# A change to a kernel

A Trainium2 kernel in raw Bass. Each change is traced through the code before it is run; then its result is given, and at the end why.

## The inputs

From the reference program:

~~~python
kernel_name = 'mk_cond_resid_d1_seqx_r2_6b83ad'
~~~

The reference program's inputs, by name, type and shape:

~~~text
x: float32 [16, 512, 512]
itok_BxS_0_999: int32 [16, 512]
itok_BxS_0_4: int32 [16, 512]
cond_512: float32 [16, 256]
cond_64: float32 [16, 64]
fside_Bx32_0: float32 [16, 32]
mask_BxS_ik0: int32 [16, 512]
L0_cond_pw_g: float32 [500, 512]
L0_cond_pw_b: float32 [500, 512]
L0_cond_cp_g: float32 [5, 512]
L0_cond_cp_b: float32 [5, 512]
L0_cond_tm_g: float32 [5, 512]
L0_cond_tm_b: float32 [5, 512]
L0_cond_ms_g: float32 [3, 512]
L0_cond_ms_b: float32 [3, 512]
L0_cond_mem_W1: float32 [256, 512]
L0_cond_mem_b1: float32 [512]
L0_cond_mem_W2: float32 [512, 512]
L0_cond_mem_b2: float32 [512]
L0_cond_mem_g: float32 [512]
L0_cond_mem_be: float32 [512]
L0_cond_noi_W1: float32 [64, 512]
L0_cond_noi_b1: float32 [512]
L0_cond_noi_W2: float32 [512, 512]
L0_cond_noi_b2: float32 [512]
L0_cond_noi_g: float32 [512]
L0_cond_noi_be: float32 [512]
L0_cond_res_W1: float32 [32, 512]
L0_cond_res_b1: float32 [512]
L0_cond_res_W2: float32 [512, 512]
L0_cond_res_b2: float32 [512]
L0_cond_res_g: float32 [512]
L0_cond_res_be: float32 [512]
L0_cond_int_W1: float32 [3072, 512]
L0_cond_int_b1: float32 [512]
L0_cond_int_W2: float32 [512, 512]
L0_cond_int_b2: float32 [512]
L0_cond_int_g: float32 [512]
L0_cond_int_be: float32 [512]
L0_cond_aw: float32 [6]
~~~

## The kernel

This version passes the check below. Parts that the changes do not touch are left out, as marked.

~~~python
from contextlib import ExitStack
import numpy as np
import concourse.bass as bass
from concourse import mybir
from concourse.alu_op_type import AluOpType as ALU
BATCHES, TOKENS, D = 16, 512, 512
P = 128
TT = TOKENS // P
FT = D // P
KT = 4 * FT
PAIRS = KT // 2
SLOTS = 4
STAGE = 6
EPS = 1e-5
NETS = 3
NR = NETS * 32
# ... lines 17 to 23 left out
def build(nc, x, xT, ids, pid, small, small_at, tm_g, ms_g, rows, net_vecs, pw, cp, W1s, W2s, int_W1, int_W2, out):
# ... lines 25 to 29 left out
    stats_dram = nc.dram_tensor("token_stats", (2, P, 2 * TT), f32, kind="Internal").ap()
    with ExitStack() as ctx:
        def sb(name, shape, dt=f32):
            return ctx.enter_context(nc.sbuf_tensor(name, shape, dt))
        def sem(name):
            return ctx.enter_context(nc.semaphore(name))
# ... lines 36 to 38 left out
        xc = sb("xc", [P, FT, TOKENS])
        stats_bc = sb("stats_bc", [P, P, 2, TT])
        r_sb = sb("r_sb", [P, TT, D])
        cat_hi = sb("cat_hi", [P, SLOTS, 2, TOKENS], f32r)
        with ExitStack() as before:
            v_ring = before.enter_context(nc.sbuf_tensor("v_ring", [P, SLOTS, 2, TOKENS], f32))
        cat_lo = sb("cat_lo", [P, SLOTS, 2, TOKENS], f32r)
        with ExitStack() as prologue:
            def scratch(name, shape, dt=f32):
                return prologue.enter_context(nc.sbuf_tensor(name, shape, dt))
# ... lines 49 to 51 left out
            net_hidT = scratch("net_hidT", [P, NETS * FT, 32])
# ... lines 53 to 61 left out
        with ExitStack() as before:
            keep = before.enter_context(nc.sbuf_tensor("keep", [P, NETS * FT, D], f32))
# ... lines 64 to 72 left out
        scaled = sb("scaled", [P, TOKENS], f32r)
        ids_sb = sb("ids_sb", [P, TOKENS], i32)
# ... lines 75 to 84 left out
        xmv = sb("xmv", [P, TT, 2])
        xve = sb("xve", [P, TT])
        xrs = sb("xrs", [P, TT])
        x_pack = sb("x_pack", [P, 2, 2, TT])
        split = sb("split", [P, 2, TT])
# ... lines 90 to 97 left out
        frs = sb("frs", [P, TT])
        net_g = sb("net_g", [NR, D])
        nst = sb("nst", [P, 6])
        nmv = sb("nmv", [P, 2])
        nrs = sb("nrs", [P, 2])
        def part(name, *dims):
            at, n = small_at[name]
            v = small_sb[:, at:at + n]
            return v.rearrange("p (a b) -> p a b", b=dims[0]) if dims else v
        w_mix, ident, cls_val = part("aw"), part("identity"), part("class_of")
        b1_cols, ib1_cols = part("b1T"), part("ib1T")
        sT, shifts, fold = part("sT", BATCHES), part("shifts", 5), part("fold")
        stage = [r_sb[:, 0, :], r_sb[:, 1, :], stage_more[:, 0, :], stage_more[:, 1, :], r_sb[:, 2, :], r_sb[:, 3, :]]
        tab_raw = y_sb[:, 2:4, :]
        net_be = rows_bc[0:NR, 2, :]
        hid_ps = ctx.enter_context(nc.psum_tensor("hid_ps", [P, FT, D], f32))
# ... lines 114 to 119 stand in the diff
        net_rows_in = sem("net_rows_in")
        table_in = sem("table_in")
        tab_cleared = sem("tab_cleared")
        sum_in = [sem(f"sum_in{k}") for k in range(FT)]
        stage_in = [sem(f"stage_in{i}") for i in range(STAGE)]
        mod_in = [sem(f"mod_in{k}") for k in range(FT, KT)]
        pe_used = sem("pe_used")
        dve_used = sem("dve_used")
        act_used = sem("act_used")
        half_ready = sem("half_ready")
        cols_cleared = sem("cols_cleared")
        mix_max = sem("mix_max")
        mix_exp = sem("mix_exp")
        mix_ready = sem("mix_ready")
        dve_chain = sem("dve_chain")
        sum_begun = sem("sum_begun")
        sum_done = sem("sum_done")
        sum_hi_done = sem("sum_hi_done")
        sum_lo_done = sem("sum_lo_done")
# ... lines 139 to 150 left out
        batch_summed = sem("batch_summed")
        batch_rows = sem("batch_rows")
        batch_turned = sem("batch_turned")
        batch_bias_ready = sem("batch_bias_ready")
        x_in = sem("x_in")
        xT_in = sem("xT_in")
        ids_in = sem("ids_in")
        stats_out = sem("stats_out")
        stats_in = [sem(f"stats_in{i}") for i in range(2)]
        stored = [sem(f"stored{t}") for t in range(TT)]
        rows_in = [sem(f"rows_in{t}") for t in range(TT)]
        class_rows_in = [sem(f"class_rows_in{t}") for t in range(TT)]
        added = [sem(f"added{t}") for t in range(TT)]
        path_ready = sem("path_ready")
        class_ready = sem("class_ready")
        xve_done = sem("xve_done")
# ... lines 167 to 174 stand in the diff
        frs_done = sem("frs_done")
        xstat = sem("xstat")
        xaggr = sem("xaggr")
        x_lo_done = sem("x_lo_done")
        centred = sem("centred")
        onehot_ready = sem("onehot_ready")
        scaled_ready = sem("scaled_ready")
        v_done = sem("v_done")
        ts_lo_done = sem("ts_lo_done")
        h_lo_done = sem("h_lo_done")
        ymul = sem("ymul")
        yadd = sem("yadd")
        ystat = sem("ystat")
        yaggr = sem("yaggr")
        yscaled = sem("yscaled")
        hid_lo_done = sem("hid_lo_done")
# ... lines 191 to 209 left out
        def wait(eng, s, value):
            if not isinstance(value, int) or value > 0:
# ... lines 212 to 218 left out
        NETW2 = [add(W2s[n], k * P) for k in range(FT) for n in range(NETS)]
# ... lines 220 to 233 left out
            if n in DVE_TILES:
                eng.wait_ge(dve_used, count(DVE_TILES, n))
        def slot(n):
            return n % SLOTS
        block = ctx.enter_context(nc.Block())
        @block.sync
        def _(sp):
            def load_x(b):
                wait(sp, ymul, TT * b)
                sp.dma_start(x_sb[:, :, :], x_v[b]).then_inc(x_in, 16)
            def load_ids(b):
                wait(sp, onehot_ready, b)
                wait(sp, scaled_ready, b)
                sp.dma_start(ids_sb[:, :], ids[b]).then_inc(ids_in, 16)
            def load_xT(b):
# ... lines 249 to 255 stand in the diff
                wait(sp, centred, FT * b)
                wait(sp, scaled_ready, b)
                for v in range(2):
                    sp.dma_start(stats_bc[64 * v:64 * v + 64, :, :, :].rearrange("q p s t -> q (p s t)"),
                                 stats_dram[v].rearrange("p m -> (p m)").partition_broadcast(64)
                                 ).then_inc(stats_in[v], 16)
            def store(b, t):
                sp.wait_ge(added[t], 16 * (b + 1))
                sp.dma_start(out_v[b][:, t, :], r_sb[:, t, :]).then_inc(stored[t], 16)
            def stage_load(n):
                src, rows_in_tile = tiles[n]
                if n >= STAGE:
                    released(sp, n - STAGE)
                sp.dma_start(stage[n % STAGE][0:rows_in_tile, :], src).then_inc(stage_in[n % STAGE], 16)
            def mod_load(i):
                kind, f = ORDER[i]
                row = SOURCE[kind] * D + f * P
                sp.dma_start(w1_raw[:, i, :], int_W1[row:row + P, :]).then_inc(mod_in[i - FT], 16)
            sp.dma_start(small_sb[:, :], small).then_inc(small_in, 16)
            load_x(0)
            load_xT(0)
            sp.wait_ge(tab_cleared, 1)
            for base in (HI, LO, AGAIN):
                sp.dma_start(tab_raw[base:base + 5, 0, :], tm_g).then_inc(table_in, 16)
                sp.dma_start(tab_raw[base + SCL:base + SCL + 3, 1, :], ms_g).then_inc(table_in, 16)
            for k in range(FT):
                for j in range(NETS):
                    row = (2 + j) * D + k * P
                    sp.dma_start(keep[:, NETS * k + j, :], int_W1[row:row + P, :]).then_inc(sum_in[k], 16)
                if k == 1:
                    load_ids(0)
                    sp.dma_start(row_ids[:, :], pid).then_inc(row_ids_in, 16)
# ... lines 288 to 295 left out
            for i, v in enumerate((net_b2[:, :], net_g[:, :], net_be)):
                sp.dma_start(v, net_vecs[:, i, :]).then_inc(net_rows_in, 16)
# ... lines 298 to 308 left out
            def chunk(b, first=False, last=False):
                if not (first or last):
# ... lines 311 to 313 left out
                if not first:
# ... lines 315 to 317 left out
                if first:
                    sp.wait_ge(batch_rows, 1)
                    sp.dma_start(rows_bc[:, :, :], rows.partition_broadcast(P)).then_inc(rows_bc_in, 16)
                if not first:
                    for t in range(1, TT):
                        store(b - 1, t)
            chunk(0, first=True)
            chunk(1)
            with sp.Fori(0, BATCHES - 3) as i:
                chunk(i + 2)
            chunk(BATCHES - 1, last=True)
            for t in range(TT):
                sp.wait_ge(out_ready, TT * (BATCHES - 1) + t + 1)
                sp.dma_start(out_v[BATCHES - 1][:, t, :], r_sb[:, t, :]).then_inc(stored[t], 16)
            for t in range(TT):
                sp.wait_ge(stored[t], 16 * BATCHES)
        @block.gpsimd
        def _(pool):
            def rstd(stat_sem, stat_count, ve, ve_sem, rs, rs_sem, mv, cols, nth):
                pool.wait_ge(stat_sem, stat_count)
                pool.tensor_tensor(ve[:, cols], mv[:, cols, 1], eps_col[:, cols], ALU.add).then_inc(ve_sem, 1)
                pool.wait_ge(ve_sem, nth)
# ... lines 340 to 346 stand in the diff
                if isinstance(b, int) and b == 0:
                    return
                pool.nop(nofuse=True)
                pool.tensor_copy(x_pack[:, 0, 0, :], xmv[:, :, 0]).then_inc(x_packed, 1)
# ... lines 351 to 371 stand in the diff
                pool.nop(nofuse=True)
                pool.tensor_copy(path_now[:, :], row_ids[:, bass.ds(b * 2 * TT, TT)]).then_inc(path_ready, 1)
                pool.wait_ge(path_ready, b + 1)
                pool.nop(nofuse=True)
            def class_ids(b):
                for t in range(TT):
                    wait(pool, class_rows_in[t], 16 * b)
                pool.nop(nofuse=True)
                pool.tensor_copy(class_now[:, :], row_ids[:, bass.ds(b * 2 * TT + TT, TT)]).then_inc(class_ready, 1)
                pool.wait_ge(class_ready, b + 1)
                pool.nop(nofuse=True)
            def gather(b, t):
                wait(pool, yscaled, TT * (b - 1) + t + 1)
                pool.nop(nofuse=True)
                pool.indirect_dma_start(pw_rows[:, t, :], None, pw[:, :],
                                        bass.IndirectOffsetOnAxis(ap=path_now[:, t:t + 1], axis=0)
                                        ).then_inc(rows_in[t], 16)
            def gather_class(b, t):
                pool.wait_ge(ymul, TT * b + t + 1)
                pool.nop(nofuse=True)
# ... lines 392 to 398 left out
            def add_x(b, t):
                pool.wait_ge(out_ready, TT * b + t + 1)
                pool.nop(nofuse=True)
                pool.dma_start(r_sb[:, t, :], x_v[b][:, t, :], accum_op=ALU.add).then_inc(added[t], 16)
            def sum_low(k):
                pool.wait_ge(sum_hi_done, k + 1)
                pool.tensor_tensor(w1_lo[:, k, :], w1_raw[:, k, :], w1_hi[:, k, :].bitcast(f32),
                                   ALU.subtract).then_inc(sum_lo_done, 1)
            def net_rstd():
                pool.wait_ge(net_stats, 1)
                pool.tensor_tensor(nrs[0:NR, 0:1], nmv[0:NR, 1:2], eps_col[0:NR, 0:1], ALU.add).then_inc(net_ve, 1)
                pool.wait_ge(net_ve, 1)
                pool.tensor_tensor(nrs[0:NR, 1:2], nrs[0:NR, 0:1], minus_half[0:NR, 0:1], ALU.pow).then_inc(net_rs, 1)
            pool.memset(tab_raw, 0.0).then_inc(tab_cleared, 1)
            pool.memset(class_cols[:, :, :].bitcast(f32), 0.0).then_inc(cols_cleared, 1)
            pool.memset(minus_half[:, :], -0.5).then_inc(half_ready, 1)
            pool.memset(eps_col[:, :], EPS).then_inc(half_ready, 1)
# ... lines 416 to 430 stand in the diff
            class_ids(0)
            for t in range(TT):
                gather(0, t)
            for t in range(TT):
                gather_class(0, t)
            for t in range(TT):
                y_rstd(0, t)
# ... lines 438 to 449 stand in the diff
                    for t in (2, 3):
                        y_rstd(b, t)
                if not last:
                    gather(b + 1, 2)
                    gather(b + 1, 3)
                    class_ids(b + 1)
                if not first:
                    out_rstd(b - 1, 0)
                    add_x(b - 1, 0)
                    out_rstd(b - 1, 1)
                if not (first or last):
                    x_rstd(b + 1)
                if not first:
                    add_x(b - 1, 1)
                    out_rstd(b - 1, 2)
# ... lines 465 to 469 left out
                if not first:
# ... lines 471 to 474 left out
            chunk(0, first=True)
# ... lines 476 to 482 left out
        def _(act):
            def sum_first(k):
                act.wait_ge(sum_in[k], 16 * NETS)
                act.activation(w1_raw[:, k, :], keep[:, NETS * k, :], ACT.Copy, scale=w_mix[:, 2:3]).then_inc(sum_begun, 1)
            def sum_high(k):
                act.wait_ge(sum_done, 2 * (k + 1))
                act.activation(w1_hi[:, k, :], w1_raw[:, k, :], ACT.Copy).then_inc(sum_hi_done, 1)
# ... lines 490 to 498 left out
            def nets_silu():
                act.wait_ge(pe_used, count(PE_TILES, NET[-1]))
                act.wait_ge(cols_cleared, 2)
                for i in range(NETS * FT):
                    act.activation(net_hidT[:, i, 0:BATCHES], o_ps[:, 0, i * BATCHES:(i + 1) * BATCHES],
                                   ACT.Silu, bias=b1_cols[:, i:i + 1]).then_inc(net_silu, 1)
            def x_high(b, i):
                act.wait_ge(xT_in, 16 * (b + 1))
                wait(act, used, 6 * (b - 1) + 5 + i)
                act.activation(cat_hi[:, slot(i), :, :], xc[:, 2 * i:2 * i + 2, :], ACT.Copy).then_inc(x_hi_done, 1)
            def ts_high(b, j):
                act.wait_ge(v_done, FT * b + j + 1)
                act.activation(cat_hi[:, slot(TS0 + j), :, :], v_ring[:, slot(TS0 + j), :, :], ACT.Copy).then_inc(ts_hi_done, 1)
            def h_high(b, i):
                act.wait_ge(filled, 6 * b + FT + i + 1)
                act.wait_ge(used, 6 * b + 3 + i)
                act.activation(cat_hi[:, slot(H0 + i), :, :], made_ps[:, :, :], ACT.Copy).then_inc(h_hi_done, 1)
            def y_hat(b, t):
                act.wait_ge(yscaled, TT * b + t + 1)
                act.wait_ge(yrs_done, TT * b + t + 1)
                act.activation(y_sb[:, t, :], y_sb[:, t, :], ACT.Copy, scale=yrs[:, t:t + 1]).then_inc(yhat_done, 1)
            def hidden(b, h):
                act.wait_ge(hid_done, FT * b + h + 1)
                wait(act, second_done, TT * b)
                act.activation(z_sb[:, h, :], hid_ps[:, h, :], ACT.Silu,
                               bias=batch_bias[:, h, bass.ds(b, 1)]).then_inc(z_done, 1)
            def hidden_high(b, i):
                act.wait_ge(z_done, FT * b + 2 * i + 2)
                act.activation(hid_hi[:, 2 * i:2 * i + 2, :], z_sb[:, 2 * i:2 * i + 2, :], ACT.Copy).then_inc(hid_hi_done, 1)
            act.wait_ge(mix_max, 1)
# ... lines 529 to 540 stand in the diff
            sum_high(2)
            sum_high(3)
            def first_chunk():
                w_high(4)
                w_high(5)
                w_high(6)
                w_high(7)
# ... lines 548 to 555 stand in the diff
                w_high(13)
                ts_high(0, 2)
                w_high(14)
                w_high(15)
                ts_high(0, 3)
                for t in range(TT):
                    y_hat(0, t)
                x_high(1, 0)
                h_high(0, 0)
                x_high(1, 1)
                h_high(0, 1)
                for k in range(FT):
                    w2_high(k)
                act.wait_ge(batch_bias_ready, FT)
                for h in range(FT):
                    hidden(0, h)
# ... lines 572 to 600 left out
                last_hidden(h)
        @block.vector
        def _(dve):
            def link(ins):
                links[0] += 1
                ins.then_inc(dve_chain, 1)
                dve.wait_ge(dve_chain, links[0])
            def x_stats(b, t):
                if t == 0:
                    dve.wait_ge(x_in, 16 * (b + 1))
                dve.bn_stats(xst[:, t, :], x_sb[:, t, :]).then_inc(xstat, 1)
                dve.wait_ge(xstat, TT * b + t + 1)
                dve.nop(nofuse=True)
                dve.bn_aggr(xmv[:, t, :], xst[:, t, :]).then_inc(xaggr, 1)
            def x_low(b, i):
                dve.wait_ge(x_hi_done, 2 * b + i + 1)
# ... lines 617 to 627 stand in the diff
                mean = stats_bc[:, :, 0, :].rearrange("q p t -> q t p").unsqueeze(1).to_broadcast([P, FT, TT, P])
                v = xc[:, :, :].rearrange("q f (t p) -> q f t p", t=TT)
# ... lines 630 to 638 stand in the diff
                    dve.wait_ge(biased, FT - 1)
                    dve.wait_ge(hid_done, 1)
# ... lines 641 to 646 stand in the diff
                                         ids_sb[:, :].rearrange("q (t p) -> q t p", t=TT), cls_val[:, 0:1],
                                         stats_bc[:, :, 1, :].rearrange("q p t -> q t p"),
                                         ALU.is_equal, ALU.mult).then_inc(scaled_ready, 1)
            def ts_mult(b, j):
                dve.wait_ge(filled, 6 * b + j + 1)
                if j == 0 or (isinstance(b, int) and b == 0):
                    dve.wait_ge(centred, FT * b + (j + 1 if isinstance(b, int) and b == 0 else FT))
                if j < 2:
                    wait(dve, hid_done, FT * b)
                else:
                    dve.wait_ge(used, 6 * b + j - 1)
                dve.tensor_tensor(v_ring[:, slot(TS0 + j), :, :], made_ps[:, :, :],
                                  xc[:, j:j + 1, :].to_broadcast([P, 2, TOKENS]), ALU.mult).then_inc(v_done, 1)
            def ts_low(b, j):
                dve.wait_ge(ts_hi_done, FT * b + j + 1)
                dve.tensor_tensor(cat_lo[:, slot(TS0 + j), :, :], v_ring[:, slot(TS0 + j), :, :],
                                  cat_hi[:, slot(TS0 + j), :, :].bitcast(f32), ALU.subtract).then_inc(ts_lo_done, 1)
            def h_low(b, i):
                dve.wait_ge(h_hi_done, 2 * b + i + 1)
                dve.tensor_tensor(cat_lo[:, slot(H0 + i), :, :], made_ps[:, :, :],
                                  cat_hi[:, slot(H0 + i), :, :].bitcast(f32), ALU.subtract).then_inc(h_lo_done, 1)
            def y_mul(b, t):
                dve.wait_ge(rows_in[t], 16 * (b + 1))
                dve.wait_ge(xrs_done, b + 1)
                wait(dve, filled, 6 * b)
                dve.scalar_tensor_tensor(y_sb[:, t, :], x_sb[:, t, :], xmv[:, t, 0:1], pw_rows[:, t, 0:D],
                                         ALU.subtract, ALU.mult).then_inc(ymul, 1)
            def y_add(b, t):
                n = TT * b + t + 1
                dve.wait_ge(ymul, n)
                dve.scalar_tensor_tensor(y_sb[:, t, :], y_sb[:, t, :], xrs[:, t:t + 1], pw_rows[:, t, D:2 * D],
                                         ALU.mult, ALU.add).then_inc(yadd, 1)
# ... lines 679 to 681 left out
                dve.nop(nofuse=True)
                dve.bn_aggr(ymv[:, t, :], yst[:, t, :]).then_inc(yaggr, 1)
            def y_norm(b, t):
# ... lines 685 to 687 left out
                dve.scalar_tensor_tensor(y_sb[:, t, :], y_sb[:, t, :], ymv[:, t, 0:1], pw_rows[:, t, 0:D],
                                         ALU.subtract, ALU.mult).then_inc(yscaled, 1)
            def hidden_low(b, i):
                dve.wait_ge(hid_hi_done, 2 * b + i + 1)
                dve.tensor_tensor(hid_lo[:, 2 * i:2 * i + 2, :], z_sb[:, 2 * i:2 * i + 2, :],
                                  hid_hi[:, 2 * i:2 * i + 2, :].bitcast(f32), ALU.subtract).then_inc(hid_lo_done, 1)
            def out_stats(b, t, o_in):
# ... lines 695 to 702 left out
                dve.nop(nofuse=True)
                dve.bn_aggr(fmv[:, t, :], fst[:, t, :]).then_inc(faggr, 1)
                dve.wait_ge(faggr, n)
                dve.scalar_tensor_tensor(o, o, fmv[:, t, 0:1], g_bc, ALU.subtract, ALU.mult).then_inc(fnum, 1)
            def last_low(h):
                dve.wait_ge(last_hi_done, h + 1)
                dve.tensor_tensor(hid_lo[:, h, :], z_sb[:, h, :], hid_hi[:, h, :].bitcast(f32),
                                  ALU.subtract).then_inc(last_lo_done, 1)
            def offset_x(t):
                dve.wait_ge(ymul, TT * BATCHES)
                dve.tensor_tensor(x_sb[:, t, :], x_sb[:, t, :], be_bc, ALU.add).then_inc(x_offset, 1)
            def last_sum(t):
                n = TT * (BATCHES - 1) + t + 1
                dve.wait_ge(fnum, n)
                dve.wait_ge(frs_done, n)
                dve.wait_ge(x_offset, t + 1)
                dve.wait_ge(stored[t], 16 * (BATCHES - 1))
                dve.scalar_tensor_tensor(r_sb[:, t, :], o_sb[:, t % 2, :], frs[:, t:t + 1], x_sb[:, t, :],
                                         ALU.mult, ALU.add).then_inc(out_ready, 1)
            def out_sum(b, t):
                n = TT * b + t + 1
                dve.wait_ge(fnum, n)
                dve.wait_ge(frs_done, n)
# ... lines 726 to 745 stand in the diff
                    dve.scalar_tensor_tensor(w1_raw[:, k, :], keep[:, NETS * k + j, :], w_mix[:, 2 + j:3 + j], w1_raw[:, k, :],
                                             ALU.mult, ALU.add).then_inc(sum_done, 1)
                    dve.wait_ge(sum_done, 2 * k + j)
            def w_low(i):
                n, j = MOD[i - FT], SOURCE[ORDER[i][0]]
                dve.wait_ge(act_used, count(ACT_TILES, n))
                dve.scalar_tensor_tensor(w1_lo[:, i, :], w1_raw[:, i, :], w_mix[:, j:j + 1],
                                         w1_hi[:, i, :].bitcast(f32), ALU.mult, ALU.subtract).then_inc(dve_used, 1)
            def w2_low(k):
                n = W2[k]
                dve.wait_ge(act_used, count(ACT_TILES, n))
                dve.tensor_tensor(w2_lo[:, k, :], stage[n % STAGE], w2_hi[:, k, :].bitcast(f32),
                                  ALU.subtract).then_inc(dve_used, 1)
            def class_columns():
                dve.wait_ge(cols_cleared, 1)
# ... lines 761 to 768 left out
                for cols, at, shift in groups:
                    dve.tensor_tensor(cols[:, :, LO + at:LO + at + 5], shift,
                                      cols[:, :, HI + at:HI + at + 5].bitcast(f32),
                                      ALU.subtract).then_inc(cols_ready, 1)
            def class_rows():
                dve.wait_ge(class_summed, 1)
                link(dve.tensor_copy(class_bias[:, :], o_ps[:, 1, :]))
                dve.tensor_tensor(class_bias[AGAIN:AGAIN + 32, :], o_ps[AGAIN:AGAIN + 32, 1, :],
                                  class_bias[AGAIN:AGAIN + 32, :].bitcast(f32),
                                  ALU.subtract).then_inc(class_bias_ready, 1)
            def nets_stats():
                dve.wait_ge(pe_used, count(PE_TILES, NETW2[-1]))
                dve.wait_ge(net_rows_in, 16 * 3)
                link(dve.tensor_tensor(net_h[:, :], o_ps[0:NR, 0, :], net_b2[:, :], ALU.add))
                link(dve.bn_stats(nst[0:NR, :], net_h[:, :]))
                dve.bn_aggr(nmv[0:NR, :], nst[0:NR, :]).then_inc(net_stats, 1)
            def nets_norm():
                dve.wait_ge(net_rs, 1)
                link(dve.tensor_scalar(net_h[:, :], net_h[:, :], nmv[0:NR, 0:1], nrs[0:NR, 1:2],
                                       ALU.subtract, ALU.mult))
                link(dve.tensor_tensor(net_h[:, :], net_h[:, :], net_g[:, :], ALU.mult))
                dve.tensor_tensor(net_h[:, :], net_h[:, :], net_be, ALU.add).then_inc(m_rows, 1)
            def nets_weigh():
                dve.wait_ge(net_turned, 1)
                turned = o_ps[:, 0, 0:FT * NR].rearrange("p (k q) -> p k q", q=NR)
                for n in range(NETS):
                    cols = slice(32 * n, 32 * n + BATCHES)
                    dve.tensor_scalar(mT[:, :, cols], turned[:, :, cols], w_mix[:, 2 + n:3 + n], None,
                                      ALU.mult).then_inc(mT_ready, 1)
            def batch_copy():
                dve.wait_ge(batch_summed, 1)
                dve.tensor_copy(net_h[:, :], o_ps[0:NR, 1, :]).then_inc(batch_rows, 1)
            def add_b1():
                dve.wait_ge(batch_turned, 1)
                for h in range(FT):
                    dve.tensor_scalar(batch_bias[:, h, :], o_ps[:, 0, h * BATCHES:(h + 1) * BATCHES],
                                      ib1_cols[:, h:h + 1], None, ALU.add).then_inc(batch_bias_ready, 1)
            links = [0]
            dve.wait_ge(small_in, 16)
            link(dve.reduce_max(w_tmp[:, 1:2], w_mix, AX.X))
            dve.tensor_scalar(w_tmp[:, 0:1], w_tmp[:, 1:2], -1.0, None, ALU.mult).then_inc(mix_max, 1)
            dve.wait_ge(mix_exp, 1)
            link(dve.reduce_sum(w_tmp[:, 2:3], w_mix, AX.X))
            link(dve.reciprocal(w_tmp[:, 3:4], w_tmp[:, 2:3]))
            dve.tensor_scalar(w_mix, w_mix, w_tmp[:, 3:4], None, ALU.mult).then_inc(mix_ready, 1)
            dve.wait_ge(mix_ready, 1)
            def first_chunk():
# ... lines 816 to 826 stand in the diff
                w_low(4)
                w_low(5)
                ts_mult(0, 0)
                centre_tile(1)
                w_low(6)
                ts_low(0, 0)
                w_low(7)
                ts_mult(0, 1)
                centre_tile(2)
                centre_tile(3)
                ts_low(0, 1)
                w_low(8)
                w_low(9)
                dve.wait_ge(tables_ready, 1)
                y_mul(0, 0)
# ... lines 842 to 861 left out
                x_low(1, 0)
# ... lines 863 to 866 left out
                x_low(1, 1)
# ... lines 868 to 881 left out
            def chunk(b, last=False):
# ... lines 883 to 896 left out
                out_stats(b - 1, 0, o_ps[:, 0, :])
# ... lines 898 to 903 left out
                out_stats(b - 1, 1, o_ps[:, 1, :])
# ... lines 905 to 908 left out
                out_stats(b - 1, 2, o_ps[:, 0, :])
                h_low(b, 0)
                out_sum(b - 1, 2)
                if not last:
                    x_low(b + 1, 0)
                h_low(b, 1)
                out_stats(b - 1, 3, o_ps[:, 1, :])
# ... lines 916 to 920 left out
                if not last:
                    x_low(b + 1, 1)
# ... lines 923 to 942 left out
        def _(pe):
            def nets_hidden(n):
                parts = (0, 1) if n == 0 else (n + 1,)
                for c in parts:
                    stage_wait(pe, NET[c])
                for h in range(FT):
                    i = n * FT + h
                    for c in parts:
                        depth = tiles[NET[c]][1]
                        ins = pe.matmul(o_ps[:, 0, i * BATCHES:(i + 1) * BATCHES],
                                        stage[NET[c] % STAGE][0:depth, h * P:(h + 1) * P], sT[0:depth, c, :],
                                        start=(c == parts[0]), stop=(c == parts[-1]))
                ins.then_inc(pe_used, len(parts))
            def class_sum(i):
# ... lines 957 to 959 left out
                pe.matmul(o_ps[:, 1, :], class_cols[:, i, :], w1_hi[:, FT + i, :], start=(i == 0), stop=False)
                ins = pe.matmul(o_ps[:, 1, :], class_cols[:, i, :], w1_lo[:, FT + i, :], start=False, stop=(i == MODS - 1))
                if i == MODS - 1:
                    ins.then_inc(class_summed, 1)
            def nets_output(i):
                if i == 0:
                    pe.wait_ge(cols_cleared, 2)
                    pe.wait_ge(net_silu, NETS * FT)
                k, n = i // NETS, i % NETS
                stage_wait(pe, NETW2[i])
                pe.matmul(o_ps[32 * n:32 * n + 32, 0, :], net_hidT[:, n * FT + k, :], stage[NETW2[i] % STAGE],
                          start=(k == 0), stop=(k == FT - 1)).then_inc(pe_used, 1)
            def nets_turn():
                pe.wait_ge(m_rows, 1)
                for k in range(FT):
                    ins = pe.transpose(o_ps[:, 0, k * NR:(k + 1) * NR], net_h[:, k * P:(k + 1) * P], ident[0:NR, 0:NR])
                ins.then_inc(net_turned, 1)
            def batch_sum(i):
                if i == 0:
                    pe.wait_ge(cols_cleared, 3)
                    pe.wait_ge(mT_ready, NETS)
                    pe.wait_ge(class_bias_ready, 1)
                k, j = i // NETS, i % NETS
                ins = pe.matmul(o_ps[32 * j:32 * j + 32, 1, :], mT[:, k, 32 * j:32 * j + 32], keep[:, i, :],
                                start=(k == 0), stop=(k == FT - 1))
                if i == NETS * FT - 1:
                    ins.then_inc(batch_summed, 1)
            def batch_turn():
                pe.wait_ge(batch_rows, 1)
                for k in range(FT):
                    ins = pe.matmul(o_ps[:, 0, k * BATCHES:(k + 1) * BATCHES], net_h[:, k * P:(k + 1) * P], fold[0:NR, :],
                                    start=True, stop=True)
                ins.then_inc(batch_turned, 1)
            def fill(b, j):
                if j == 0:
                    wait(pe, h_lo_done, 2 * b)
                    pe.wait_ge(scaled_ready, b + 1)
                    if isinstance(b, int) and b == 0:
# ... lines 998 to 1000 left out
                for i in range(2):
                    ins = pe.matmul(made_ps[:, i, :], class_tab[:, i, j * P:(j + 1) * P], scaled[:, :],
                                    start=True, stop=True)
                ins.then_inc(filled, 1)
            def fill_h(b, i):
# ... lines 1006 to 1010 left out
                for half in range(2):
                    f = 2 * i + half
                    for t in range(TT):
                        ins = pe.transpose(made_ps[:, half, t * P:(t + 1) * P], y_sb[:, t, f * P:(f + 1) * P], ident)
                ins.then_inc(filled, 1)
            def first_part(k, h, start=False, stop=False):
                hi, lo = cat_hi[:, slot(k // 2), k % 2, :], cat_lo[:, slot(k // 2), k % 2, :]
# ... lines 1018 to 1027 left out
                elif n < H0:
                    pe.wait_ge(ts_lo_done, FT * b + n - TS0 + 1)
            def pair(b, n):
                pair_ready(b, n)
                for k in (2 * n, 2 * n + 1):
                    if isinstance(b, int) and b == 0:
                        pe.wait_ge(dve_used, count(DVE_TILES, MOD[k - FT]))
                    for h in range(FT):
                        ins = first_part(k, h)
                ins.then_inc(used, 1)
            def first_pair(b):
                pair_ready(b, 0)
                pe.wait_ge(onehot_ready, b + 1)
                for h in range(FT):
                    pe.wait_ge(z_done, FT * (b - 1) + h + 1)
                    bias(h, start=True)
# ... lines 1044 to 1049 stand in the diff
                    pe.wait_ge(x_lo_done, k // 2 + 1)
                    for h in range(FT):
                        ins = first_part(k, h, start=(k == 0))
                    if k % 2:
                        ins.then_inc(used, 1)
                    if k == 2:
                        fill(0, 0)
            def half_pair(b, n, half):
                if half == 0:
                    pair_ready(b, n)
                for h in range(FT):
                    ins = first_part(2 * n + half, h)
                if half:
                    ins.then_inc(used, 1)
            def last_pairs(b, h):
                if h == 0:
# ... lines 1066 to 1071 left out
                if h == 0 and isinstance(b, int) and b == 0:
# ... lines 1073 to 1079 left out
            def second(b, t):
                if t == 0:
                    pe.wait_ge(hid_lo_done, 2 * (b + 1))
                    if isinstance(b, int) and b == 0:
# ... lines 1084 to 1086 left out
                acc = o_ps[:, t % 2, :]
                for k in range(FT):
                    pe.matmul(acc, hid_hi[:, k, cols], w2_hi[:, k, :], start=(k == 0), stop=False)
                    pe.matmul(acc, hid_lo[:, k, cols], w2_hi[:, k, :], start=False, stop=False)
                    ins = pe.matmul(acc, hid_hi[:, k, cols], w2_lo[:, k, :], start=False, stop=(k == FT - 1))
                ins.then_inc(second_done, 1)
            def last_second(k):
                pe.wait_ge(last_lo_done, k + 1)
                for t in range(TT):
                    if k == 0 and t == 0:
                        pe.wait_ge(h_lo_done, 2 * BATCHES)
                    if k == 0 and t >= 2:
                        pe.wait_ge(o_done, TT * (BATCHES - 1) + t - 3)
                    cols = slice(t * P, (t + 1) * P)
                    pe.matmul(last_ps[t], hid_hi[:, k, cols], w2_hi[:, k, :], start=(k == 0), stop=False)
                    pe.matmul(last_ps[t], hid_lo[:, k, cols], w2_hi[:, k, :], start=False, stop=False)
                    ins = pe.matmul(last_ps[t], hid_hi[:, k, cols], w2_lo[:, k, :], start=False, stop=(k == FT - 1))
# ... lines 1104 to 1114 stand in the diff
                    nets_output(i)
                fill(0, 3)
                pair(0, 4)
                pair(0, 5)
                for i in range(6, NETS * FT):
                    nets_output(i)
                for i in range(6):
                    class_sum(i)
                fill_h(0, 0)
                for i in range(6, MODS):
                    class_sum(i)
                fill_h(0, 1)
                last_pairs(0, 0)
                nets_turn()
                last_pairs(0, 1)
                for i in range(NETS * FT):
# ... lines 1131 to 1134 left out
            def chunk(b, last=False):
                if isinstance(b, int) and b == 1:
# ... lines 1137 to 1173 left out
def kernel(**inputs):
# ... lines 1175 to 1178 left out
    def put(name, a):
        a = np.ascontiguousarray(a)
        arrays[name] = a
        return nc.dram_tensor(name, a.shape, mybir.dt.from_np(a.dtype), kind="ExternalInput").ap()
# ... lines 1183 to 1203 left out
    net_vecs = np.zeros((NETS, 32, 3, D), np.float32)
# ... lines 1205 to 1244 left out
~~~

## The check

Each version is built for the chip and then run in the instruction-level simulator with its race detector on. The run must end, and the outputs must be finite and agree with the reference within bounds. A version can fail by a data race, a semaphore race, a deadlock, NaN or inf, wrong values, a read of memory that it has not written, or a refusal by the build. The simulator fills memory that was never written with NaN and refuses most reads of bytes that still belong to an earlier tile.

## Change 1, to the kernel above

~~~diff
--- before.py
+++ after.py
@@ -114,6 +114,9 @@
         made_ps = ctx.enter_context(nc.psum_tensor("made_ps", [P, 2, TOKENS], f32))
         o_ps = ctx.enter_context(nc.psum_tensor("o_ps", [P, 2, D], f32))
         last_ps = [made_ps[:, 0, :], made_ps[:, 1, :], o_ps[:, 0, :], o_ps[:, 1, :]]
+        mean_on, dev_on = v_ring[:, 3, 1, :], [cat_lo[:, 2, i, :] for i in range(2)]
+        sel_all, sel_dev = v_ring[:, 3, 0, 2 * P:3 * P], [cat_lo[:, 3, 0, i * P:(i + 1) * P] for i in range(2)]
+        dev_ps, mean_ps = o_ps[:, 0, :], o_ps[:, 1, :]
         small_in = sem("small_in")
         rows_bc_in = sem("rows_bc_in")
         row_ids_in = sem("row_ids_in")
@@ -167,8 +170,12 @@
         xrs_done = sem("xrs_done")
         xsplit = sem("xsplit")
         x_packed = sem("x_packed")
-        first_stats_out = sem("first_stats_out")
-        first_stats_in = sem("first_stats_in")
+        sel_ready = sem("sel_ready")
+        first_split = sem("first_split")
+        mean_diag = sem("mean_diag")
+        dev_diag = sem("dev_diag")
+        mean_spread = sem("mean_spread")
+        dev_spread = sem("dev_spread")
         yve_done = sem("yve_done")
         yrs_done = sem("yrs_done")
         fve_done = sem("fve_done")
@@ -249,7 +256,7 @@
                 wait(sp, v_done, FT * b)
                 sp.dma_start(xc[:, :, :].rearrange("q f j -> q (f j)"), xT[b]).then_inc(xT_in, 16)
             def spread_stats(b):
-                sp.wait_ge(x_packed, 4 * (b + 1))
+                sp.wait_ge(x_packed, 4 * b)
                 sp.dma_start(stats_dram.rearrange("v p m -> p v m"),
                              x_pack[:, :, :, :].rearrange("p v s t -> p v (s t)")).then_inc(stats_out, 16)
                 sp.wait_ge(stats_out, 16 * b)
@@ -340,7 +347,7 @@
                 pool.tensor_tensor(rs[:, cols], ve[:, cols], minus_half[:, cols], ALU.pow).then_inc(rs_sem, 1)
             def x_rstd(b):
                 if isinstance(b, int) and b == 1:
-                    pool.wait_ge(first_stats_out, 16)
+                    pool.wait_ge(dev_diag, 2)
                 else:
                     wait(pool, stats_out, 16 * (b - 1))
                 rstd(xaggr, TT * (b + 1), xve, xve_done, xrs, xrs_done, xmv, slice(0, TT), b + 1)
@@ -351,21 +358,12 @@
                 pool.tensor_copy(x_pack[:, 1, 0, :], xmv[:, :, 0]).then_inc(x_packed, 1)
                 pool.wait_ge(xrs_done, b + 1)
                 pool.tensor_tensor(split[:, 0, :], xrs[:, :], split_by[:, :], ALU.mult).then_inc(xsplit, 1)
-                pool.wait_ge(xsplit, 2 * b + 1)
+                pool.wait_ge(xsplit, 2 * b - 1)
                 pool.tensor_tensor(split[:, 1, :], split[:, 0, :], xrs[:, :], ALU.subtract).then_inc(xsplit, 1)
-                pool.wait_ge(xsplit, 2 * b + 2)
+                pool.wait_ge(xsplit, 2 * b)
                 pool.tensor_tensor(x_pack[:, 0, 1, :], split[:, 0, :], split[:, 1, :], ALU.subtract).then_inc(x_packed, 1)
-                pool.wait_ge(x_packed, 4 * b + 3)
+                pool.wait_ge(x_packed, 4 * b - 1)
                 pool.tensor_tensor(x_pack[:, 1, 1, :], xrs[:, :], x_pack[:, 0, 1, :], ALU.subtract).then_inc(x_packed, 1)
-            def spread_first():
-                pool.wait_ge(x_packed, 4)
-                pool.dma_start(stats_dram.rearrange("v p m -> p v m"),
-                               x_pack[:, :, :, :].rearrange("p v s t -> p v (s t)")).then_inc(first_stats_out, 16)
-                pool.wait_ge(first_stats_out, 16)
-                for v in range(2):
-                    pool.dma_start(stats_bc[64 * v:64 * v + 64, :, :, :].rearrange("q p s t -> q (p s t)"),
-                                   stats_dram[v].rearrange("p m -> (p m)").partition_broadcast(64)
-                                   ).then_inc(first_stats_in, 16)
             def path_ids(b):
                 for t in range(TT):
                     wait(pool, rows_in[t], 16 * b)
@@ -416,15 +414,21 @@
             pool.memset(split_by[:, :], 4097.0).then_inc(half_ready, 1)
             pool.memset(net_hidT[:, :, :], 0.0).then_inc(cols_cleared, 1)
             pool.memset(mT[:, :, :], 0.0).then_inc(cols_cleared, 1)
+            pool.memset(v_ring[:, 3, 0, 0:P // 2], 1.0).then_inc(sel_ready, 1)
+            pool.memset(v_ring[:, 3, 0, P // 2:P + P // 2], 0.0).then_inc(sel_ready, 1)
+            pool.memset(v_ring[:, 3, 0, P + P // 2:3 * P], 1.0).then_inc(sel_ready, 1)
             pool.wait_ge(cols_cleared, 3)
             pool.wait_ge(half_ready, 3)
+            pool.wait_ge(sel_ready, 3)
             x_rstd(0)
-            spread_first()
+            pool.wait_ge(xrs_done, 1)
+            sum_low(0)
+            pool.wait_ge(sum_lo_done, 1)
             pool.wait_ge(tab_hi_done, 1)
             pool.tensor_tensor(class_tab[LO:LO + 32, :, :], tab_raw[LO:LO + 32, :, :],
                                class_tab[LO:LO + 32, :, :].bitcast(f32), ALU.subtract).then_inc(tables_ready, 1)
             pool.wait_ge(tables_ready, 1)
-            for k in range(FT):
+            for k in range(1, FT):
                 sum_low(k)
             pool.wait_ge(row_ids_in, 16)
             path_ids(0)
@@ -438,12 +442,11 @@
             def chunk(b, first=False, last=False):
                 if first:
                     x_rstd(b + 1)
+                    net_rstd()
                 if not last:
                     path_ids(b + 1)
                     gather(b + 1, 0)
                     gather(b + 1, 1)
-                if first:
-                    net_rstd()
                 if not first:
                     for t in (2, 3):
                         gather_class(b, t)
@@ -529,12 +532,12 @@
             act.activation(w_mix, w_mix, ACT.Exp, bias=w_tmp[:, 0:1]).then_inc(mix_exp, 1)
             act.wait_ge(mix_ready, 1)
             x_high(0, 0)
+            sum_first(0)
             x_high(0, 1)
             act.wait_ge(table_in, 16 * 6)
             act.activation(class_tab[:, :, :], tab_raw, ACT.Copy).then_inc(tab_hi_done, 1)
-            sum_first(0)
+            sum_high(0)
             sum_first(1)
-            sum_high(0)
             sum_first(2)
             sum_high(1)
             sum_first(3)
@@ -548,8 +551,8 @@
                 ts_high(0, 0)
                 w_high(8)
                 w_high(9)
+                nets_silu()
                 ts_high(0, 1)
-                nets_silu()
                 w_high(10)
                 w_high(11)
                 w_high(12)
@@ -617,11 +620,8 @@
                 dve.tensor_tensor(cat_lo[:, slot(i), :, :], xc[:, 2 * i:2 * i + 2, :],
                                   cat_hi[:, slot(i), :, :].bitcast(f32), ALU.subtract).then_inc(x_lo_done, 1)
             def stats_here(b):
-                if isinstance(b, int) and b == 0:
-                    dve.wait_ge(first_stats_in, 32)
-                else:
-                    for v in range(2):
-                        dve.wait_ge(stats_in[v], 16 * b)
+                for v in range(2):
+                    dve.wait_ge(stats_in[v], 16 * b)
             def centre(b):
                 dve.wait_ge(x_lo_done, 2 * (b + 1))
                 stats_here(b)
@@ -630,9 +630,8 @@
                 dve.tensor_tensor(v, v, mean, ALU.subtract).then_inc(centred, FT)
             def centre_tile(f):
                 dve.wait_ge(x_lo_done, f // 2 + 1)
-                stats_here(0)
-                v = xc[:, f, :].rearrange("q (t p) -> q t p", t=TT)
-                dve.tensor_tensor(v, v, stats_bc[:, :, 0, :].rearrange("q p t -> q t p"), ALU.subtract).then_inc(centred, 1)
+                dve.wait_ge(mean_spread, 1)
+                dve.tensor_tensor(xc[:, f, :], xc[:, f, :], mean_ps, ALU.subtract).then_inc(centred, 1)
             def onehots(b):
                 dve.wait_ge(ids_in, 16 * (b + 1))
                 if isinstance(b, int) and b == 1:
@@ -641,6 +640,11 @@
                 else:
                     wait(dve, used, 6 * (b - 1) + 1)
                 dve.tensor_scalar(onehot[:, :], ids_sb[:, :], cls_val[:, 0:1], None, ALU.is_equal).then_inc(onehot_ready, 1)
+                if isinstance(b, int) and b == 0:
+                    dve.wait_ge(dev_spread, 1)
+                    dve.scalar_tensor_tensor(scaled[:, :], ids_sb[:, :], cls_val[:, 0:1], dev_ps,
+                                             ALU.is_equal, ALU.mult).then_inc(scaled_ready, 1)
+                    return
                 stats_here(b)
                 wait(dve, filled, 6 * (b - 1) + FT)
                 dve.scalar_tensor_tensor(scaled[:, :].rearrange("q (t p) -> q t p", t=TT),
@@ -726,20 +730,26 @@
                 wait(dve, stored[t], 16 * b)
                 dve.scalar_tensor_tensor(r_sb[:, t, :], o_sb[:, t % 2, :], frs[:, t:t + 1], be_bc,
                                          ALU.mult, ALU.add).then_inc(out_ready, 1)
+            def diagonal(out, stat):
+                return dve.tensor_tensor(out.rearrange("q (t p) -> q t p", t=TT), ident.unsqueeze(1).to_broadcast([P, TT, P]),
+                                         stat.unsqueeze(2).to_broadcast([P, TT, P]), ALU.mult)
             def x_means():
                 dve.wait_ge(xaggr, TT)
                 dve.nop(nofuse=True)
-                dve.tensor_copy(x_pack[:, 0, 0, :], xmv[:, :, 0]).then_inc(x_packed, 1)
-                dve.tensor_copy(x_pack[:, 1, 0, :], xmv[:, :, 0]).then_inc(x_packed, 1)
-            def x_packs():
+                diagonal(mean_on, xmv[:, :, 0]).then_inc(mean_diag, 1)
+            def x_deviations():
                 dve.wait_ge(xrs_done, 1)
-                dve.tensor_scalar(split[:, 0, :], xrs[:, :], 4097.0, None, ALU.mult).then_inc(xsplit, 1)
-                dve.wait_ge(xsplit, 1)
-                dve.tensor_tensor(split[:, 1, :], split[:, 0, :], xrs[:, :], ALU.subtract).then_inc(xsplit, 1)
-                dve.wait_ge(xsplit, 2)
-                dve.tensor_tensor(x_pack[:, 0, 1, :], split[:, 0, :], split[:, 1, :], ALU.subtract).then_inc(x_packed, 1)
-                dve.wait_ge(x_packed, 3)
-                dve.tensor_tensor(x_pack[:, 1, 1, :], xrs[:, :], x_pack[:, 0, 1, :], ALU.subtract).then_inc(x_packed, 1)
+                dve.tensor_scalar(split[:, 0, :], xrs[:, :], 4097.0, None, ALU.mult).then_inc(first_split, 1)
+                dve.wait_ge(first_split, 1)
+                dve.tensor_tensor(split[:, 1, :], split[:, 0, :], xrs[:, :], ALU.subtract).then_inc(first_split, 1)
+                dve.wait_ge(first_split, 2)
+                dve.tensor_tensor(x_pack[:, 0, 1, :], split[:, 0, :], split[:, 1, :], ALU.subtract).then_inc(first_split, 1)
+                dve.wait_ge(first_split, 3)
+                dve.tensor_tensor(x_pack[:, 1, 1, :], xrs[:, :], x_pack[:, 0, 1, :], ALU.subtract).then_inc(first_split, 1)
+                dve.wait_ge(first_split, 4)
+                dve.nop(nofuse=True)
+                for i in range(2):
+                    diagonal(dev_on[i], x_pack[:, i, 1, :]).then_inc(dev_diag, 1)
             def sum_blocks(k):
                 dve.wait_ge(sum_begun, k + 1)
                 for j in (1, 2):
@@ -816,11 +826,12 @@
                 class_columns()
                 for t in range(TT):
                     x_stats(0, t)
+                x_low(0, 0)
                 x_means()
-                x_low(0, 0)
-                x_packs()
+                sum_blocks(0)
+                x_deviations()
                 x_low(0, 1)
-                for k in range(FT):
+                for k in range(1, FT):
                     sum_blocks(k)
                 onehots(0)
                 centre_tile(0)
@@ -1044,6 +1055,13 @@
                     first_part(0, h)
                     ins = first_part(1, h)
                 ins.then_inc(used, 1)
+            def spread_first():
+                pe.wait_ge(sel_ready, 3)
+                pe.wait_ge(mean_diag, 1)
+                pe.matmul(mean_ps, sel_all, mean_on, start=True, stop=True).then_inc(mean_spread, 1)
+                pe.wait_ge(dev_diag, 2)
+                pe.matmul(dev_ps, sel_dev[0], dev_on[0], start=True, stop=False)
+                pe.matmul(dev_ps, sel_dev[1], dev_on[1], start=False, stop=True).then_inc(dev_spread, 1)
             def x_pairs():
                 for k in range(FT):
                     pe.wait_ge(sum_lo_done, k + 1)
@@ -1104,11 +1122,12 @@
                     if k == FT - 1:
                         ins.then_inc(second_done, 1)
             def first_chunk():
+                spread_first()
                 x_pairs()
+                for n in range(NETS):
+                    nets_hidden(n)
                 fill(0, 1)
                 pair(0, 2)
-                for n in range(NETS):
-                    nets_hidden(n)
                 fill(0, 2)
                 pair(0, 3)
                 for i in range(6):
~~~

### Trace

1. Hunks in order.
   - Names: `mean_on` is `v_ring[:, 3, 1, :]`, `sel_all` is `v_ring[:, 3, 0, 256:384]`. `dev_on[i]` is `cat_lo[:, 2, i, :]`, `sel_dev[i]` is `cat_lo[:, 3, 0, 128i:128i+128]`. `dev_ps` and `mean_ps` are banks 0 and 1 of `o_ps`.
   - Semaphores: two go, six come.
   - SP `spread_stats`: the `x_packed` target becomes `4 * b`.
   - Pool `x_rstd`: b == 1 waits `dev_diag` 2; `xsplit` and `x_packed` targets shift; the DMA `spread_first` goes.
   - Pool prologue: three memsets of `v_ring` slot 3; `sum_low(0)` moves ahead of the table subtraction. Pool chunk: `net_rstd` moves earlier.
   - ACT: `sum_first(0)`, `sum_high(0)` and `nets_silu` move.
   - DVE: `centre_tile` and `onehots(0)` read PSUM; `diagonal` and `x_deviations` are new; prologue order changes.
   - PE: new `spread_first`; `nets_hidden` moves before `fill(0, 1)`.

2. Which bytes do the selectors hold? `v_ring` is allocated inside `with ExitStack() as before:` and released, then `cat_lo` is allocated with the same shape and element size, so they share an address. `ts_low` reads `v_ring` and writes `cat_lo` at the same slot, consistent with that. The memsets put 1 in columns 0:64, 0 in 64:192 and 1 in 192:384. Hence `sel_dev[0]` is 64 ones then 64 zeros, `sel_dev[1]` 64 zeros then 64 ones, and `sel_all` all ones. All 384 columns are written, and PE waits `sel_ready` 3.

3. Is the arithmetic right? `diagonal` gives `out[q, t*128+p] = ident[q,p] * stat[q,t]`. A matmul computes lhsT.T @ rhs, so with `sel_all` each output partition receives `mean[p,t]` at column `t*128+p`. That is the order the removed `"q p t -> q t p"` view gave. For deviations, output partitions 0-63 get the high part and 64-127 the low part, matching the old `64 * v:64 * v + 64` broadcast. `x_pack[:, 0, 1, :]` is high and `x_pack[:, 1, 1, :]` is low. Values agree.

4. Are operands legal? The mean matmul is f32 with f32, the deviation pair f32r with f32r. Each output is 512 fp32 columns, one bank. The Trainium skill's PSUM page allows a VectorE instruction one PSUM tensor input: `centre_tile` has `xc` plus `mean_ps`, `onehots` has `ids_sb` plus `dev_ps`. GpSimd touches only SBUF. The f32r selector bytes come from an f32 memset of exact 0 and 1; `class_cols` is likewise cleared through `bitcast(f32)` and read as f32r. The skill does not say that such a producer is refused.

5. Can `dev_diag` or `mean_diag` precede its data? `x_means` waits `xaggr` 4. `x_deviations` waits `xrs_done` 1, then `first_split` 1, 2, 3, 4 around its four dependent steps, then two diagonals. Each same-engine read after write has its semaphore.

6. Does scratch get overwritten early? `x_low` writes `cat_lo` slots 0 and 1. `ts_mult(0, 0)` writes slot 2 and `ts_mult(0, 1)` slot 3. DVE has by then waited `dev_spread` 1 in `onehots(0)` and `mean_spread` 1 in `centre_tile(0)`. The first deviation matmul has no increment, but the TensorE page says MATMULs complete in program order, so the second's covers it. The Pool memsets precede these through PE's `sel_ready` wait. `mean_on` (half 1) is disjoint from the memsets (half 0).

7. Bank 0 reuse: `nets_hidden(0)` now writes `o_ps[:, 0, ...]` earlier. Can it meet DVE's read of `dev_ps`? It follows `x_pairs`, which calls `fill(0, 0)` at k == 2, and that waits `scaled_ready` 1, the increment of that read. The read is complete.

8. Bank 1: `centre_tile(1)` can read `mean_ps` while PE runs `nets_hidden` in bank 0; different banks. The next write of bank 1 is `class_sum(0)`, after `pair(0, 5)`, whose `pair_ready` waits `ts_lo_done` 4. DVE issues `ts_low(0, 3)` after `centre_tile(3)`, so this is closed too.

9. Prologue order, deadlock? DVE: `x_low(0, 0)` needs `x_high(0, 0)`, ACT's first of the group. `sum_blocks(0)` needs `sum_first(0)`, fed by SP DMAs. `x_deviations` needs Pool's `x_rstd(0)`, which needs `xaggr` 4, already given, and Pool's own memsets. Then Pool `sum_low(0)` needs ACT `sum_high(0)`, which needs `sum_done` 2 from `sum_blocks(0)`. ACT's `x_high(0, 1)` and table copy need only DMAs. PE blocks in `spread_first` on `dev_diag` 2, and DVE first depends on PE in `onehots(0)`, after all `sum_blocks`. No cycle.

10. `nets_silu` before `ts_high(0, 1)`: ACT waits for `nets_hidden`. PE reaches that after `x_pairs`, which needs `sum_lo_done` 4 and `scaled_ready` 1, none needing `ts_high(0, 1)`. DVE's `ts_mult(0, 1)` needs `fill(0, 1)`, now after `nets_hidden`. `nets_hidden` needs only stage loads; the SP loop ordering them is left out. The `nets_output(0)` overwrite of bank 0 still waits `net_silu` 12.

11. `net_rstd` ahead of `path_ids(1)`: it needs `net_stats`, from PE's `nets_output` through DVE. The prints show no need there for a gather of batch 1; `gather(1, 0)` itself waits on `yscaled`, a batch-0 event. DVE's exact position for `nets_stats` is left out.

12. Counters. For b = 1: two copies give `x_packed` 2; `xsplit` waits are 1 and 2; the third pack gives 3, matching `4 * b - 1`; the fourth gives 4, matching SP's `4 * b`. For b = 2: `xsplit` 3 and 4, `x_packed` 7 then 8. For b = 15: 29, 30, 59, 60. `stats_out` and `stats_in` were already 16 per batch from b = 1, since batch 0 had its own semaphores.

13. Removed waits: `first_stats_out` guarded `x_pack` and `split` against `x_rstd(1)`. Now `dev_diag` 2 follows DVE's last read of both. `first_stats_in` guarded `stats_bc`, which batch 0 no longer reads; SP fills it first for b = 1, after `centred` 4 and `scaled_ready` 1. `xrs` reuse is paced by `xaggr`, unchanged.

14. Weighing: no fault found. The riskiest access is the early rewrite of bank 0 by `nets_hidden`, closed by `pe.wait_ge(scaled_ready, b + 1)` in `fill(0, 0)`. Residual doubt lies in unprinted SP load order and in f32r bytes written under an f32 name. The forecast is a pass.

Verdict before the run: it passes the check (chance of passing: 85 in 100).

### Result

The version read memory that it had not written, or went out of bounds.

~~~text
RuntimeError: Attempt to read data for sbuf tensor cat_lo (id: 14) accessed memory that's potentially conflicting with
  - v_ring (line 44, 
~~~

## Trying a fix

The message says that a read through `cat_lo` touched bytes potentially in conflict with `v_ring`, the tensor of line 44; the rest is cut off. The two names share an address, and bytes last written as `v_ring` still belong to it. The three memsets fill slot 3, half 0, columns 0:384 through `v_ring`, but `sel_dev` names columns 0:256 through `cat_lo`. The mean matmul reads only `v_ring` names; the first deviation matmul then reads `sel_dev[0]` and is refused. The change set this off by taking `sel_dev` from `cat_lo`. A repair has to write columns 0:256 as `cat_lo`, which the f32r operand needs, and 256:384 as `v_ring`. The third memset straddles column 256, so it is split and the count becomes 4. `mean_on` and `dev_on` are already written and read under one name each.

~~~diff
--- before.py
+++ after.py
@@ -415,10 +415,11 @@
             pool.memset(net_hidT[:, :, :], 0.0).then_inc(cols_cleared, 1)
             pool.memset(mT[:, :, :], 0.0).then_inc(cols_cleared, 1)
-            pool.memset(v_ring[:, 3, 0, 0:P // 2], 1.0).then_inc(sel_ready, 1)
-            pool.memset(v_ring[:, 3, 0, P // 2:P + P // 2], 0.0).then_inc(sel_ready, 1)
-            pool.memset(v_ring[:, 3, 0, P + P // 2:3 * P], 1.0).then_inc(sel_ready, 1)
+            pool.memset(cat_lo[:, 3, 0, 0:P // 2].bitcast(f32), 1.0).then_inc(sel_ready, 1)
+            pool.memset(cat_lo[:, 3, 0, P // 2:P + P // 2].bitcast(f32), 0.0).then_inc(sel_ready, 1)
+            pool.memset(cat_lo[:, 3, 0, P + P // 2:2 * P].bitcast(f32), 1.0).then_inc(sel_ready, 1)
+            pool.memset(sel_all, 1.0).then_inc(sel_ready, 1)
             pool.wait_ge(cols_cleared, 3)
             pool.wait_ge(half_ready, 3)
-            pool.wait_ge(sel_ready, 3)
+            pool.wait_ge(sel_ready, 4)
             x_rstd(0)
             pool.wait_ge(xrs_done, 1)
@@ -1057,5 +1058,5 @@
                 ins.then_inc(used, 1)
             def spread_first():
-                pe.wait_ge(sel_ready, 3)
+                pe.wait_ge(sel_ready, 4)
                 pe.wait_ge(mean_diag, 1)
                 pe.matmul(mean_ps, sel_all, mean_on, start=True, stop=True).then_inc(mean_spread, 1)
~~~

Each selector is now written and read under the same name, and the four memsets cover columns 0:384 with the same values as before. Both waiters ask for 4, the full count. The f32 view of an f32r tensor follows the memset of `class_cols`. The risks are an ownership check coarser than the column ranges, since both names live in slot 3, and a later fault hidden by this early stop. Both look smaller than the case for a pass. Chance of passing: 84 in 100.

The patched version passed the check.

The run confirms that the checker accepts the selectors once each is written under the name that reads it; it says nothing of a chip, where the patched version was not run. The patch only quiets the check: addresses, values and order stay, and it gives up nothing but one more memset. "A repair has to write" is too strong: taking `sel_dev` from other scratch is another place to mend, untried.

## Why change 1 failed

The deciding rule comes from the check: most reads of bytes that still belong to an earlier tile are refused, this matmul's among them. Before the change, the printed writers `x_low`, `ts_low` and `h_low` all wrote `cat_lo` under its own name before PE read it.

A chip would read the same ones and zeros, since PE's `sel_ready` wait already followed every memset. Only the checker objects; the chip was not run.

The trace in hindsight. Step 2 went wrong. It saw that the two tensors "share an address" and concluded "All 384 columns are written, and PE waits `sel_ready` 3". It took a write under `v_ring` to count as a write for a read under `cat_lo`, though the check's own sentence refuses "most reads of bytes that still belong to an earlier tile".

The comparison with `ts_low` misled. That line reads `v_ring` and writes `cat_lo`, so each read uses the name that last wrote the bytes.

Step 14 left "f32r bytes written under an f32 name" as a doubt about dtype. The patched version still writes through an f32 view, so the dtype was not the obstacle; the tensor name was. Step 4 made the same slip when it wrote that `class_cols` is "likewise" cleared: `class_cols[:, :, :].bitcast(f32)` is a view of the tensor that is later read, while `sel_dev` was filled under another tensor's name. Step 14's "no fault found" and its choice of the bank 0 rewrite as the riskiest access follow from these slips. Steps 3, 7 and 12 hold on the printed lines.

To carry over. When scratch views are placed in a tensor that overlays a released one, check for every read that the last write of those bytes used the same tensor name. Matching addresses, values and semaphores do not satisfy this checker.
